# A change to a kernel

A Trainium2 kernel in raw Bass. Each change is traced through the code before it is run; then its result is given, and at the end why.

## The inputs

From the reference program:

~~~python
kernel_name = 'mk_macaron_d1_jaxref_r8_aa1f4d'
~~~

The reference program's inputs, by name, type and shape:

~~~text
L0_attn_x: float32 [4, 512, 256]
L0_attn_W_in: float32 [256, 256]
L0_attn_W_out: float32 [256, 256]
L0_attn_log_A: float32 [32, 8]
L0_attn_W_dt: float32 [32, 256]
L0_attn_b_dt: float32 [32]
L0_ffn_gate_w: float32 [16, 256]
L0_ffn_gate_b: float32 [16]
L0_ffn_w1_shared: float32 [256, 176]
L0_ffn_w2_shared: float32 [176, 256]
L0_ffn_w3_shared: float32 [256, 176]
L0_ffn_w1_routed: float32 [16, 256, 176]
L0_ffn_w2_routed: float32 [16, 176, 256]
L0_ffn_w3_routed: float32 [16, 256, 176]
~~~

## The kernel

This version passes the check below. Parts that the changes do not touch are left out, as marked.

~~~python
import concourse.bass as bass
from concourse import mybir
from contextlib import ExitStack
import numpy as np
B, T, D = 4, 512, 256
H = 176
NE, TOPK = 16, 4
HEADS = 32
P = 128
N = B * T
NT = N // P
DC = D // P
HC = H // 2
HB = H - P
HD = P + 64
NSLOT_MAX = (N * TOPK + NE * (P - 1)) // P
UN = 4
NS = NSLOT_MAX
NT_TE = -(-NS // UN) * UN
STEPS = NT + NS
LAG_X, LAG_H, LAG_T, LAG_Y = 0, 1, 2, 4
PE_UN = 2 * UN
NHD = 4
DVE_UP = (0, 1, 2, 3, 15)
POOL_UP = tuple(e for e in range(NE) if e not in DVE_UP)
SH_ENDS, SH_ALL = 10, NT + 1
CHAIN_HIGHS = {2: (7, 8), 3: (9, 10), 4: (11, 12), 5: (13,), 6: (14,)}
TERMS = TOPK + 1
LOADS_AFTER = (1, 4, 7, 10, 13)
EPS = 1e-5
W13 = DC * 2 * H
W2C = 2 * D
WE = W13 + W2C
GS = 2 * H + NE
WSH = DC * GS + W2C
MCH = 256
NMC = N // MCH
MT = MCH // P
M_LAG = 4
MAMBA_E = 12
MW = 3 * DC * D
UP_AGAIN = [sum(e >= MAMBA_E for e in u) for u in (DVE_UP, POOL_UP)]
SET_SIGMOID, SET_SQRT, SET_LN_EXP, SET_SILU = 2, 3, 6, 18
C_ID, C_TOK, C_IE, C_J128, C_ONE, C_GB, C_MB = 0, 128, 144, 160, 176, 177, 193
NCST = C_MB + 4
H_TRI, H_ONE, H_I128, H_INS = 0, 128, 256, 384
NHCST = 384 + NT_TE
def build(nc, x_d, w13r_d, w2r_d, w13s_d, w2s_d, wm_d, cst_d, hcst_d, out_d):
    f32, f32r, f16, i32, u32 = (mybir.dt.float32, mybir.dt.float32r, mybir.dt.float16,
                                mybir.dt.int32, mybir.dt.uint32)
    ALU = mybir.AluOpType
    ACT = mybir.ActivationFunctionType
    AX = mybir.AxisListType
    ds = bass.ds
    ctx = ExitStack()
    with ctx:
        def sb(name, shape, dt=f32):
            return ctx.enter_context(nc.sbuf_tensor(name, shape, dt))
        def sem(name):
            return ctx.enter_context(nc.semaphore(name))
        xn_dram = nc.dram_tensor("xn_scratch", (N, D), f32, kind="Internal").ap()
        sh_dram = nc.dram_tensor("shared_scratch", (N, D), f32, kind="Internal").ap()
        ys_dram = nc.dram_tensor("ys_scratch", (NS * P, D), f32, kind="Internal").ap()
        w_base = -(-nc.sbuf_base // 32) * 32
        w_routed = sb("w_routed", [P, NE, 2, WE], f32r)
        w_shared = sb("w_shared", [P, 2, WSH], f32r)
        raw_routed = [nc.alloc_sbuf_tensor_at(f"raw_routed{g}", [P, 2, 2, WE], f32, offset=w_base + g * 4 * WE * 4)
                      for g in range(NE // 2)]
        raw_shared = nc.alloc_sbuf_tensor_at("raw_shared", [P, 2, WSH], f32, offset=w_base + NE * 2 * WE * 4)
        mroom = nc.alloc_sbuf_tensor_at("mamba_room", [P, (NE - MAMBA_E) * 2 * WE], f32, offset=w_base + MAMBA_E * 2 * WE * 4)
        stage = [sb("stage0", [P, WSH]), sb("stage1", [P, WE])]
        xres = sb("xres", [P, NT, D])
        ring_r = sb("ring_r", [P, 2048], f32r)
        ring_f = sb("ring_f", [P, 2048])
        xT = [[ring_r[:, (b * 2 + h) * 256:(b * 2 + h + 1) * 256] for h in range(2)] for b in range(2)]
        hT = [[ring_r[:, 1024 + (b * 2 + h) * 256:1024 + (b * 2 + h + 1) * 256] for h in range(2)] for b in range(2)]
        xg = [ring_f[:, k * D:(k + 1) * D] for k in range(UN)]
        hid = [ring_f[:, 1024 + b * 2 * P:1024 + (b + 1) * 2 * P] for b in range(2)]
        up = [stage[1][:, 512 + b * H:512 + (b + 1) * H] for b in range(2)]
        yb = [ring_f[:, 1536 + b * D:1536 + (b + 1) * D] for b in range(2)]
        ring_h = ring_f[:, :].bitcast(f16)
        oh = ring_h[:, 2048:3072].rearrange("p (t k e) -> p t k e", t=NT, k=TOPK)
        prod = ring_f[:, 0:1024].rearrange("p (t k e) -> p t k e", t=NT, k=TOPK)
        pickA = [ring_h[:, b * 512:(b + 1) * 512].rearrange("p (k s) -> p k s", k=TOPK) for b in range(3)]
        picks = ([ring_h[:, 1536 + b * TOPK * NS:1536 + (b + 1) * TOPK * NS] for b in range(4)]
                 + [stage[0][:, 336 + b * TOPK * NS // 2:336 + (b + 1) * TOPK * NS // 2].bitcast(f16) for b in range(2)])
        pickB, pickS = ([picks[b].rearrange("p (k s) -> p k s", k=TOPK) for b in (h, h + 2, 4 + h)] for h in range(2))
        cst = sb("cst", [P, NCST])
        hcst = sb("hcst", [P, NHCST], f16)
        ident = cst[:, C_ID:C_ID + P]
        w2_shared = raw_shared[0:HC, 1, DC * GS:WSH]
        sh_out = [ring_f[:, 1536 + b * D:1536 + (b + 1) * D] for b in range(2)]
        hTs = [raw_shared[:, 0, DC * GS + b * 256:DC * GS + (b + 1) * 256] for b in range(2)] + [stage[1][:, 512:768]]
        lg = sb("lg", [P, NT, NE])
        lg_room = lg[:, :, :].rearrange("p t e -> p (t e)")
        stats = lg_room[:, 0:NT * 6].rearrange("p (t s) -> p t s", s=6)
        mv = lg_room[:, NT * 6:NT * 8].rearrange("p (t s) -> p t s", s=2)
        veps = lg_room[:, NT * 8:NT * 9]
        ntmp = lg_room[:, NT * 9:NT * 10]
        rstd = sb("rstd", [P, NT])
        nmr = sb("nmr", [P, NT])
        rt = [stage[0], stage[1]]
        si = sb("si", [P, NT * TOPK], i32)
        wk = sb("wk", [P, NT * TOPK])
        te = sb("te", [1, NT_TE], i32)
        tokidx = sb("tokidx", [P, NS], i32)
        nega = sb("nega", [P, DC])
        r0 = lambda a, b: rt[0][:, a:b]
        r1 = lambda a, b: rt[1][:, a:b]
        v8 = r0(0, 128).rearrange("p (t k) -> p t k", k=8)
        i8 = r0(128, 256).bitcast(u32).rearrange("p (t k) -> p t k", k=8)
        wsum = r0(320, 336)
        rawlg = r1(0, 256)
        gsum = r1(0, 256)
        gexc = r1(256, 512)
        cmpj = r1(768, 1024)
        ntl = r1(1040, 1056)
        tbx = r1(1072, 1088)
        off = r1(1088, 1104)
        ctd = r1(1104, 1120)
        teq = r1(1128, 1128 + NT_TE // 2).bitcast(f16)
        m_w = [stage[0][:, 0:512], stage[0][:, 512:1024], stage[1][:, 0:512]]
        m_xT = [mroom[:, b * 512:(b + 1) * 512] for b in range(2)]
        m_xp = mroom[:, 1024:1536]
        m_xn = [mroom[:, 1536 + b * 512:2048 + b * 512].rearrange("p (t d) -> p t d", t=MT) for b in range(2)]
        m_y = [mroom[:, 2560 + b * 512:3072 + b * 512] for b in range(2)]
        cg = [mroom[:, 3584 + b * TERMS * D:3584 + (b + 1) * TERMS * D].rearrange("p (k d) -> p k d", k=TERMS) for b in range(4)]
        xT4 = [[ring_r[:, (b * 2 + h) * 256:(b * 2 + h + 1) * 256] for h in range(2)] for b in range(4)]
        e15 = raw_routed[NE // 2 - 1][:, 1, :, :].rearrange("p h w -> p (h w)")
# ... lines 130 to 135 left out
        pb = [ctx.enter_context(nc.psum_tensor(f"bank{i}", [P, 512], f32)) for i in range(8)]
        q_xT, q_xp, q_z, q_y = pb[0:2], pb[2:5], pb[5:7], pb[7]
        p_xT, p_h, p_hT, p_y = pb[0:2], pb[2:4], pb[4:6], pb[6:8]
        p_xA, p_hA = pb[0:2] + pb[6:8], pb[2:6]
        p_hS, p_yS = [pb[7], pb[2], pb[4], pb[5]], [pb[6], pb[3]]
        p_sig, p_exc, p_slot = pb[1][:, 256:512], pb[1][:, 256:512], pb[1][:, 0:256]
        p_if4, p_rw = pb[1][:, 0:64], pb[1][:, 64:80]
        p_cnt, p_ntl, p_ctl = pb[1][:, 128:144], pb[1][:, 144:160], pb[1][:, 160:176]
        p_ctc = pb[1][:, 176:177]
        p_slotf, p_si, p_loi, p_hii = (pb[0][:, k * 64:(k + 1) * 64] for k in range(4))
        p_si, p_loi, p_hii = p_si.bitcast(i32), p_loi.bitcast(i32), p_hii.bitcast(i32)
        p_pre, p_tot, p_tok, p_te = (pb[0][:, 0:NT * NE], pb[0][:, NT * NE:2 * NT * NE], pb[1][:, 0:NS],
                                     pb[1][0:1, 128:128 + NT_TE])
        s_cst = sem("constants_loaded")
        s_hcst = sem("half_constants_loaded")
        s_x = [sem(f"x_loaded{i}") for i in range(4)]
        s_wsh = sem("shared_up_loaded")
        s_wsd = sem("shared_down_loaded")
        s_cs = [sem(f"shared_fetched{b}") for b in range(4)]
        s_sw = [sem(f"shared_written{b}") for b in range(2)]
        s_hs = sem("shared_hidden_turned")
# ... lines 157 to 182 left out
        s_y = sem("y_sums")
        s_yo = sem("y_out")
        s_yw = [sem(f"y_written{b}") for b in range(2)]
        s_sig = sem("sigmoid_ready")
# ... lines 187 to 189 left out
        s_pkb = sem("pick_tiles_ready")
        s_pka = sem("pick_slots_ready")
        s_pkd = sem("picks_used")
        s_te = sem("tile_ends_ready")
        s_ted = sem("tile_experts_summed")
        s_rt = sem("tile_experts_ready")
        s_ti = sem("token_indices_ready")
        s_cg = [[sem(f"combine_gathered{b}_{q}") for q in range(TOPK)] for b in range(4)]
        s_cd = sem("combined")
        s_dv = sem("dve_chain")
        s_fin = sem("layer_done")
        s_out = sem("out_written")
        m_s = {n: sem("m_" + n) for n in ("var", "ln", "r0", "scale", "xn", "xt", "xin", "xp", "xps", "z",
                                          "abs", "relu", "exp", "log", "sp", "a", "scan", "y", "res", "neg")}
        def tiles_of(k, ring):
            return -(-(NS - k) // ring)
        def highs(f, e):
            return e - NHD + 1 if f == 0 else NE - NHD + e - MAMBA_E + 1
        def term(f, t, q):
            pair = f * NT * TERMS + (t // 2) * 2 * TERMS
            return pair + (t % 2 * TERMS + q if tile_by_tile(f, t // 2) else 2 * q + t % 2) + 1
        def tile_by_tile(f, pair):
            return f == 1 or pair == NT // 2 - 1
        def staggered(stages):
            for s in range(NMC + M_LAG):
                for lag, stage_of in stages:
                    if 0 <= s - lag < NMC:
                        stage_of(s - lag)
        block = ctx.enter_context(nc.Block())
        def step(i, c, count, stages):
            for lag, stage in stages:
                if isinstance(i, int) and not 0 <= c - lag < count:
                    continue
                stage(i, c - lag)
# ... lines 224 to 234 left out
        def picked(t):
            return SH_ENDS + (t + 1) * (SH_ALL - SH_ENDS) // NT
        @block.sync
        def _(sp):
# ... lines 239 to 246 left out
            def load_experts(g):
                e = slice(2 * g, 2 * g + 2)
                sp.dma_start(raw_routed[g][:, :, 1, 0:W13], w13r_d[e].rearrange("e p c -> p e c")).then_inc(s_we[g], 16)
                sp.dma_start(raw_routed[g][:, :, 1, W13:WE], w2r_d[e].rearrange("e p c -> p e c")
                             ).then_inc(s_we[g], 16)
            def load_late(e):
                lo = raw_routed[e // 2][:, e % 2, 1, :]
                sp.dma_start(lo[:, 0:W13], w13r_d[e]).then_inc(s_wf[e - MAMBA_E], 16)
                sp.dma_start(lo[:, W13:WE], w2r_d[e]).then_inc(s_wf[e - MAMBA_E], 16)
            def xn_out(f, t):
                sp.wait_ge(s_xn, f * NT + t + 1)
                sp.dma_start(xn_dram[t * P:(t + 1) * P, :], xg[t % UN]).then_inc(s_xw[t % UN], 16)
            def y_out(f, i, c):
                j = i * UN + c
                sp.wait_ge(s_yo, f * STEPS + NT + j + 1)
                sp.dma_start(ys_dram[ds(j * P, P), :], yb[c % 2]).then_inc(s_yw[c % 2], 16)
            def shared_out(f, t):
                sp.wait_ge(s_yo, f * STEPS + t + 1)
                sp.dma_start(sh_dram[t * P:(t + 1) * P, :], sh_out[t % 2]).then_inc(s_sw[t % 2], 16)
            def shared_in(f, t):
                if t >= 4:
                    sp.wait_ge(s_cd, term(f, t - 4, TERMS - 1))
                sp.dma_start(cg[t % 4][:, TOPK, :], sh_dram[t * P:(t + 1) * P, :]).then_inc(s_cs[t % 4], 16)
            for f in range(2):
                if f == 1:
                    sp.wait_ge(m_s["res"], NMC)
                for t in range(NT):
                    xn_out(f, t)
                    if f == 0 and t in LOADS_AFTER:
                        load_experts(LOADS_AFTER.index(t))
                if f == 0:
                    load_experts(len(LOADS_AFTER))
                for e in range(MAMBA_E, NE - 1):
                    load_late(e)
                for t in range(6):
                    shared_out(f, t)
                sp.wait_ge(s_ht, f * STEPS + 8)
                load_late(NE - 1)
                for t in range(6, NT):
                    shared_out(f, t)
                for k in range(UN):
                    y_out(f, 0, k)
                if f == 0:
                    sp.wait_ge(s_rt, 1)
                    sp.dma_start(stage[0][:, 0:1024], wm_d[:, 0:1024]).then_inc(s_wm, 16)
                    sp.dma_start(stage[1][:, 0:512], wm_d[:, 1024:MW]).then_inc(s_wm, 16)
                with sp.Fori(1, NS // UN) as i:
                    for k in range(UN):
                        y_out(f, i, k)
                for j in range(NS // UN * UN, NS):
                    y_out(f, 0, j)
                for b in range(2):
                    sp.wait_ge(s_sw[b], 16 * (NT // 2) * (f + 1))
                for t in range(NT if f == 0 else 4):
                    shared_in(f, t)
            o_v = out_d.rearrange("(t p) d -> p t d", p=P)
            for t in range(NT):
                sp.wait_ge(s_cd, term(1, t, TERMS - 1))
                sp.dma_start(o_v[:, t:t + 1, :], xres[:, t:t + 1, :]).then_inc(s_out, 16)
                if t + 4 < NT:
                    shared_in(1, t + 4)
            sp.wait_ge(s_out, 16 * NT)
        @block.gpsimd
        def _(pool):
            def low(e, rows, cols):
                return pool.tensor_tensor(w_routed[0:rows, e, 1, cols], raw_routed[e // 2][0:rows, e % 2, 1, cols],
                                          w_routed[0:rows, e, 0, cols].bitcast(f32), ALU.subtract)
            def low_expert(f, e):
                if f == 0 and e < NHD:
                    pool.wait_ge(s_whd, e + 1)
                else:
                    pool.wait_ge(s_whi, highs(f, e))
                low(e, P, slice(W13, WE)).then_inc(s_wlo, 1)
                if e in POOL_UP:
                    low(e, P, slice(0, W13)).then_inc(s_wlo, 1)
            def norm(f, t):
                if f == 0 and t in (0, 4):
                    pool.wait_ge(s_nm, t // 4 + 1)
                if f == 1 and t == 0:
                    pool.wait_ge(s_nm, 3)
                if f == 1 or t >= UN:
                    pool.wait_ge(s_xt, f * STEPS + t - UN + 1)
                    pool.wait_ge(s_xw[t % UN], 16 * (f * (NT // UN) + t // UN))
                pool.tensor_scalar(xg[t % UN], xres[:, t, :], rstd[:, t:t + 1], nmr[:, t:t + 1], ALU.mult, ALU.add
                                   ).then_inc(s_xn, 1)
            def gather(f, j):
                if j >= UN:
                    pool.wait_ge(s_xt, f * STEPS + NT + j - UN + 1)
                pool.indirect_dma_start(xg[j % UN], None, xn_dram,
                                        bass.IndirectOffsetOnAxis(ap=tokidx[:, j:j + 1], axis=0)
                                        ).then_inc(s_g[j % UN], 16)
            def combine(f, t):
                if t >= 4:
                    pool.wait_ge(s_cd, term(f, t - 4, TERMS - 1))
                for q in range(TOPK):
                    n = t * TOPK + q
                    pool.indirect_dma_start(cg[t % 4][:, q, :], None, ys_dram,
                                            bass.IndirectOffsetOnAxis(ap=si[:, n:n + 1], axis=0)
                                            ).then_inc(s_cg[t % 4][q], 16)
            for f in range(2):
                for t in range(NT):
                    norm(f, t)
                for e in range(0 if f == 0 else MAMBA_E, NE):
                    low_expert(f, e)
                pool.wait_ge(s_ti, f + 1)
                for k in range(UN):
                    pool.wait_ge(s_xw[k], 16 * (NT // UN) * (f + 1))
                for j in range(NS):
                    gather(f, j)
                for b in range(2):
                    pool.wait_ge(s_yw[b], 16 * tiles_of(b, 2) * (f + 1))
                for t in range(NT):
                    combine(f, t)
        @block.scalar
        def _(act):
            def table(n):
                act.add_instruction(mybir.InstLoadActFuncSet(
                    name=nc.get_next_instruction_name(), act_func_set_id=n, engine=mybir.EngineType.Activation))
            def high_up(f, e):
                if e < MAMBA_E:
                    act.wait_ge(s_we[e // 2], 32)
                else:
                    act.wait_ge(s_wf[e - MAMBA_E], 32 * (f + 1))
                if e == NE - 1:
                    act.wait_ge(s_ht, f * STEPS + NT - 2)
                act.activation(w_routed[:, e, 0, 0:W13], raw_routed[e // 2][:, e % 2, 1, 0:W13], ACT.Copy)
            def high_down(e):
                act.activation(w_routed[:, e, 0, W13:WE], raw_routed[e // 2][:, e % 2, 1, W13:WE], ACT.Copy
                               ).then_inc(s_whi, 1)
            def high_expert(f, e):
                high_up(f, e)
                high_down(e)
            def deviation(n, tt):
                act.wait_ge(s_ln, n + 1)
                act.activation(rstd[:, tt], rstd[:, tt], ACT.Sqrt).then_inc(s_sd, 1)
            def act_x(base):
                def stage(i, c):
                    n, b = base + i * UN + c, c % 2
                    act.wait_ge(s_xt, n + 1)
                    act.wait_ge(s_h, n - 1)
                    act.activation(xT[b][0], p_xT[b][:, 0:DC * P], ACT.Copy).then_inc(s_xhi, 1)
                return stage
            def act_ht(base):
                def stage(i, c):
                    n, b = base + i * UN + c, c % 2
                    act.wait_ge(s_ht, n + 1)
                    act.wait_ge(s_y, n - 1)
                    act.activation(hT[b][0], p_hT[b][:, 0:2 * P], ACT.Copy).then_inc(s_hhi, 1)
                return stage
            def act_first(base):
                def stage(i, c):
                    n, b = base + i * UN + c, c % 2
                    act.wait_ge(s_h, n + 1)
                    act.wait_ge(s_ht, n - 1)
                    act.activation(up[b], p_h[b][:, H:2 * H], ACT.Copy).then_inc(s_a, 1)
                return stage
            def act_slot_out(f, base):
                def stage(i, c):
                    b = c % 2
                    act.wait_ge(s_y, base + i * UN + c + 1)
                    if not (isinstance(i, int) and i * UN + c < 2):
                        act.wait_ge(s_yw[b], 16 * (f * tiles_of(b, 2) + i * (UN // 2) + c // 2))
                    act.activation(yb[b], p_y[b][:, 0:D], ACT.Copy).then_inc(s_yo, 1)
                return stage
            def act_silu(base):
                def stage(i, c):
                    act.wait_ge(s_m, base + i * UN + c + 1)
                    act.activation(hid[c % 2][:, 0:HD + HB], hid[c % 2][:, 0:HD + HB], ACT.Silu).then_inc(s_s, 1)
                return stage
            def xs_high(f, t):
                act.wait_ge(s_xt, f * STEPS + t + 1)
                if t >= 4:
                    act.wait_ge(s_h, f * STEPS + t - 3)
                act.activation(xT4[t % 4][0], p_xA[t % 4][:, 0:DC * P], ACT.Copy).then_inc(s_xhi, 1)
            def silu(f, t):
                act.wait_ge(s_h, f * STEPS + t + 1)
                act.activation(hidk[t], p_hA[t % 4][:, 0:H], ACT.Silu).then_inc(s_a, 1)
            def logits(f, t):
                act.wait_ge(s_h, f * STEPS + t + 1)
                act.activation(rawlg[:, t * NE:(t + 1) * NE], p_hA[t % 4][:, 2 * H:GS], ACT.Copy).then_inc(s_lg, 1)
            def copy_hidden(f, n):
                act.wait_ge(s_ht, f * STEPS + n + 1)
                if n >= 3:
                    act.wait_ge(s_y, f * STEPS + n - 2)
                act.activation(hTs[n % 3][0:HC, :], p_hS[n % 4][0:HC, 0:2 * P], ACT.Copy).then_inc(s_hs, 1)
            def evict(f, t):
                act.wait_ge(s_y, f * STEPS + t + 1)
                if t >= 2:
                    act.wait_ge(s_sw[t % 2], 16 * (f * (NT // 2) + t // 2))
                act.activation(sh_out[t % 2], p_yS[t % 2][:, 0:D], ACT.Copy, scale=0.5).then_inc(s_yo, 1)
            def shared_step(f, n):
                if n < NT:
                    copy_hidden(f, n)
                evict(f, n - 2)
            def scale_pick(f, t):
                act.wait_ge(s_pkb, f * NT + t + 1)
                if t >= 3:
                    act.wait_ge(s_pkd, f * NT + t - 2)
                act.activation(pickS[t % 3], pickB[t % 3], ACT.Copy, scale=cst[:, C_TOK + t:C_TOK + t + 1]
                               ).then_inc(s_pk, 1)
            table(SET_SQRT)
            for f in range(2):
# ... lines 449 to 499 left out
                if f == 0:
                    act.wait_ge(s_y, STEPS)
                    table(SET_LN_EXP)
                    act.activation(nega[:, :], cst[:, C_MB:C_MB + DC], ACT.Exp).then_inc(m_s["neg"], 1)
                    act.wait_ge(m_s["neg"], 1)
                    act.activation(nega[:, :], nega[:, :], ACT.Copy, scale=-1.0).then_inc(m_s["neg"], 1)
                    act.wait_ge(m_s["neg"], 2)
                    def root(c):
                        tt = slice(c * MT, (c + 1) * MT)
                        act.wait_ge(m_s["var"], c + 1)
                        act.activation(rstd[:, tt], veps[:, tt], ACT.Ln).then_inc(m_s["ln"], 1)
                        act.wait_ge(m_s["ln"], c + 1)
                        act.activation(rstd[:, tt], rstd[:, tt], ACT.Exp, scale=-0.5).then_inc(m_s["r0"], 1)
# ... lines 513 to 521 left out
                    def x_in(c):
                        act.wait_ge(m_s["xt"], c + 1)
                        if c >= 2:
                            act.wait_ge(m_s["xp"], c - 1)
                        act.activation(m_xT[c % 2], q_xT[c % 2][:, :], ACT.Copy).then_inc(m_s["xin"], 1)
                    def xp_in(c):
                        act.wait_ge(m_s["xp"], c + 1)
                        if c >= 1:
                            act.wait_ge(m_s["z"], c)
                        act.activation(m_xp, q_xp[c % 3][:, :], ACT.Copy).then_inc(m_s["xps"], 1)
                    def logarithm(c):
                        b = c % 2
# ... lines 534 to 546 left out
                    def decay(c):
                        act.wait_ge(m_s["sp"], c + 1)
                        for q in range(DC):
                            qs = slice(q * MCH, (q + 1) * MCH)
                            last = act.activation(m_t[c % 2][:, qs], m_t[c % 2][:, qs], ACT.Exp,
                                                  scale=nega[:, q:q + 1])
                        last.then_inc(m_s["a"], 1)
# ... lines 554 to 556 left out
        def _(dve):
            chain = [0]
            def link(ins):
                chain[0] += 1
                ins.then_inc(s_dv, 1)
                dve.wait_ge(s_dv, chain[0])
            def mark(ins):
                chain[0] += 1
                ins.then_inc(s_dv, 1)
                return chain[0]
            def statistics(t):
                return dve.bn_stats(stats[:, t, :], xres[:, t, :])
            def variances(first, end):
                for t in range(first, end):
                    last = dve.bn_aggr(mv[:, t, :], stats[:, t, :])
                link(last)
                dve.tensor_scalar(rstd[:, first:end], mv[:, first:end, 1], EPS, None, ALU.add).then_inc(s_ln, 1)
            def scales(n, first, end):
                tt = slice(first, end)
                dve.wait_ge(s_sd, n + 1)
                link(dve.reciprocal(rstd[:, tt], rstd[:, tt]))
                dve.scalar_tensor_tensor(nmr[:, tt], mv[:, tt, 0], -1.0, rstd[:, tt], ALU.mult, ALU.mult
                                         ).then_inc(s_nm, 1)
            def dve_x(base):
                def stage(i, c):
                    b = c % 2
                    dve.wait_ge(s_xhi, base + i * UN + c + 1)
                    dve.tensor_tensor(xT[b][1], p_xT[b][:, 0:DC * P], xT[b][0].bitcast(f32),
                                      ALU.subtract).then_inc(s_xlo, 1)
                return stage
            def dve_ht(f):
                def stage(i, c):
                    b = c % 2
                    dve.wait_ge(s_hhi, f * NS + i * UN + c + 1)
                    dve.tensor_tensor(hT[b][1][:, 0:P], p_hT[b][:, 0:P], hT[b][0][:, 0:P].bitcast(f32), ALU.subtract)
                    rest = hT[b][0][64:P, P:2 * P]
                    dve.tensor_tensor(rest, p_hT[b][64:P, P:2 * P], rest.bitcast(f32), ALU.subtract).then_inc(s_hlo, 1)
                return stage
            def dve_product(base):
                def stage(i, c):
                    b = c % 2
                    dve.wait_ge(s_a, base + i * UN + c + 1)
                    dve.tensor_tensor(hid[b][:, HD:HD + HB], p_h[b][:, P:H], up[b][:, P:H], ALU.mult)
                    dve.tensor_tensor(hid[b][:, 0:H], p_h[b][:, 0:H], up[b], ALU.mult).then_inc(s_m, 1)
                return stage
            def xs_low(f, t):
                dve.wait_ge(s_xhi, f * STEPS + t + 1)
                dve.tensor_tensor(xT4[t % 4][1], p_xA[t % 4][:, 0:DC * P], xT4[t % 4][0].bitcast(f32), ALU.subtract
                                  ).then_inc(s_xlo, 1)
            def product(f, t):
                dve.wait_ge(s_a, f * STEPS + t + 1)
                dve.tensor_tensor(hidk[t], p_hA[t % 4][:, H:2 * H], hidk[t], ALU.mult).then_inc(s_m, 1)
            def high_expert(e):
                dve.wait_ge(s_we[e // 2], 32)
                dve.tensor_copy(w_routed[:, e, 0, 0:W13], raw_routed[e // 2][:, e % 2, 1, 0:W13])
                dve.tensor_copy(w_routed[:, e, 0, W13:WE], raw_routed[e // 2][:, e % 2, 1, W13:WE]
                                ).then_inc(s_whd, 1)
            def low_up(f, e):
                if f == 0 and e < NHD:
                    dve.wait_ge(s_whd, e + 1)
                else:
                    dve.wait_ge(s_whi, highs(f, e))
                up = slice(0, W13)
                dve.tensor_tensor(w_routed[:, e, 1, up], raw_routed[e // 2][:, e % 2, 1, up],
                                  w_routed[:, e, 0, up].bitcast(f32), ALU.subtract).then_inc(s_wla, 1)
# ... lines 622 to 642 left out
            def route_weights(f):
                v4 = v8[:, :, 0:TOPK]
                link(dve.tensor_reduce(wsum, v4, AX.X, ALU.add))
                link(dve.reciprocal(p_rw, wsum))
                dve.scalar_tensor_tensor(wk[:, :].rearrange("p (t k) -> p t k", k=TOPK), v4, 0.5,
                                         p_rw.unsqueeze(2).broadcast_to((P, NT, TOPK)), ALU.mult, ALU.mult)
            def route_slots(f):
# ... lines 650 to 673 left out
                for k in range(UN):
                    dve.wait_ge(s_xw[k], 16 * (NT // UN) * (f + 1))
                link(dve.tensor_tensor(prod, oh, sl.unsqueeze(2).broadcast_to((P, NT, TOPK, NE)), ALU.mult))
                link(dve.tensor_reduce(p_slotf, prod.rearrange("p t k e -> p (t k) e"), AX.X, ALU.add))
                dve.tensor_copy(si[:, :], p_slotf).then_inc(s_te, 1)
                link(dve.tensor_copy(p_si, p_slotf))
                dve.tensor_single_scalar(p_loi, p_si, P - 1, ALU.bitwise_and)
                link(dve.tensor_single_scalar(p_hii, p_si, 7, ALU.logical_shift_right))
            def pick(f, t):
                if t >= 3:
                    dve.wait_ge(s_pkd, f * NT + t - 2)
                q = slice(t * TOPK, (t + 1) * TOPK)
                dve.tensor_tensor(pickB[t % 3], hcst[:, H_INS:H_INS + NS].unsqueeze(1).broadcast_to((P, TOPK, NS)),
                                  p_hii[:, q].unsqueeze(2).broadcast_to((P, TOPK, NS)), ALU.is_equal).then_inc(s_pkb, 1)
                dve.tensor_tensor(pickA[t % 3], hcst[:, H_I128:H_I128 + P].unsqueeze(1).broadcast_to((P, TOPK, P)),
                                  p_loi[:, q].unsqueeze(2).broadcast_to((P, TOPK, P)), ALU.is_equal).then_inc(s_pka, 1)
            def route_end(f):
                dve.wait_ge(s_ted, f + 1)
                dve.wait_ge(s_pkd, (f + 1) * NT)
                dve.tensor_copy(tokidx[:, :], p_tok).then_inc(s_ti, 1)
                dve.tensor_scalar(te[:, :], p_te, float(NE - 1), None, ALU.min).then_inc(s_rt, 1)
                for b in range(2):
                    dve.memset(hid[b][:, H:HD], 0.0)
                    dve.memset(hid[b][:, HD + HB:2 * P], 0.0)
            def combine(f, i, c):
                def add(q, b):
                    t = i * 4 + 2 * c + b
                    xr = xres[:, ds(t, 1), :].rearrange("p o d -> p (o d)")
                    buf = cg[2 * c + b]
                    if q:
                        pair = f * NT * TERMS + (i * 2 + c) * 2 * TERMS
                        dve.wait_ge(s_cd, pair + (b * TERMS + q if by_tile else 2 * (q - 1) + b + 1))
                    if q == 0:
                        dve.wait_ge(s_cs[2 * c + b], 16 * (f * (NT // 4) + i + 1))
                        dve.tensor_tensor(xr, xr, buf[:, TOPK, :], ALU.add).then_inc(s_cd, 1)
                    else:
                        dve.wait_ge(s_cg[2 * c + b][q - 1], 16 * (f * (NT // 4) + i + 1))
                        dve.scalar_tensor_tensor(xr, buf[:, q - 1, :], wk[:, ds(t * TOPK + q - 1, 1)], xr,
                                                 ALU.mult, ALU.add).then_inc(s_cd, 1)
                by_tile = f == 1 or tile_by_tile(f, i * 2 + c)
                if by_tile:
                    for b in range(2):
                        for q in range(TERMS):
                            add(q, b)
                else:
                    for b in range(2):
                        dve.wait_ge(s_cg[2 * c + b][TOPK - 1], 16 * (f * (NT // 4) + i + 1))
                    for q in range(TERMS):
                        for b in range(2):
                            add(q, b)
            def quarter(q):
                dve.wait_ge(s_x[q], 16)
                for t in range(4 * q, 4 * q + 4):
                    last = statistics(t)
                return last
            def shared_up():
                dve.wait_ge(s_shi, 1)
                up = slice(0, DC * GS)
                dve.tensor_tensor(w_shared[:, 1, up], raw_shared[:, 1, up], w_shared[:, 0, up].bitcast(f32),
                                  ALU.subtract).then_inc(s_slo, 1)
            for f in range(2):
                base = f * STEPS
                if f == 0:
                    link(quarter(0))
                    variances(0, 4)
                    scales(0, 0, 4)
# ... lines 740 to 774 left out
                else:
                    newton = [0]
                    def combined(c):
# ... lines 778 to 785 left out
                        tt = slice(c * MT, (c + 1) * MT)
                        dve.tensor_scalar(veps[:, tt], mv[:, tt, 1], EPS, None, ALU.add).then_inc(m_s["var"], 1)
                    def newton_step(n):
                        def stage_of(c):
# ... lines 790 to 807 left out
                    def softplus(c):
                        dve.wait_ge(m_s["log"], c + 1)
                        dve.tensor_tensor(m_t[c % 2], m_t[c % 2], m_r[c % 2], ALU.add).then_inc(m_s["sp"], 1)
                    def scan(c):
                        dve.wait_ge(m_s["a"], c + 1)
# ... lines 813 to 822 left out
                    def residual(c):
                        dve.wait_ge(m_s["y"], c + 1)
                        xr = xres[:, c * MT:(c + 1) * MT, :]
                        dve.tensor_tensor(xr, xr, q_y[:, :].rearrange("p (t d) -> p t d", t=MT), ALU.add
                                          ).then_inc(m_s["res"], 1)
                    def next_statistics(c):
                        dve.wait_ge(m_s["res"], c + 1)
                        for t in range(c * MT, (c + 1) * MT):
                            last = statistics(t)
                        if c == NMC - 1:
                            link(last)
# ... lines 834 to 839 left out
        def _(pe):
            def mm3(out, pairs):
                terms = [(a, b) for (a0, a1, b0, b1) in pairs for a, b in ((a0, b0), (a1, b0), (a0, b1))]
                for q, (a, b) in enumerate(terms):
                    last = pe.matmul(out, a, b, start=(q == 0), stop=(q == len(terms) - 1))
                return last
            e_reg = [[pe.alloc_register(f"expert{g}_{k}") for k in range(UN)] for g in range(2)]
            def pe_experts(i, c):
                if c % UN == 0:
                    pe.reg_load(e_reg[c // UN % 2], te[0:1, ds(i * PE_UN + c, UN)])
            def routed_weights(c):
                e = pe.snap(e_reg[c // UN % 2][c % UN], min_val=0, max_val=NE - 1)
                return lambda rows, h, a, m: w_routed[0:rows, ds(e, 1), h, a:a + m]
            def pe_x(f, base):
                def stage(i, c):
                    b, k = c % 2, c % UN
                    pe.wait_ge(s_g[k], 16 * (f * tiles_of(k, UN) + i * (PE_UN // UN) + c // UN + 1))
                    if isinstance(i, int) and c < 2:
                        pe.wait_ge(s_xlo, base + c - 1)
                    for q in range(DC):
                        last = pe.transpose(p_xT[b][:, q * P:(q + 1) * P], xg[k][:, q * P:(q + 1) * P], ident)
                    last.then_inc(s_xt, 1)
                return stage
            def pe_hidden(base):
                def stage(i, c):
                    n, b = base + i * PE_UN + c, c % 2
                    w = routed_weights(c)
                    pe.wait_ge(s_xlo, n + 1)
                    if isinstance(i, int) and c < 2:
                        pe.wait_ge(s_m, n - 1)
                    mm3(p_h[b][:, 0:2 * H], [(xT[b][0][:, q * P:(q + 1) * P], xT[b][1][:, q * P:(q + 1) * P],
                                              w(P, 0, q * 2 * H, 2 * H), w(P, 1, q * 2 * H, 2 * H)) for q in range(DC)]
                        ).then_inc(s_h, 1)
                return stage
            def pe_out(f, base):
                def stage(i, c):
                    n, b = base + i * PE_UN + c, c % 2
                    w = routed_weights(c)
                    pe.wait_ge(s_hlo, f * NS + i * PE_UN + c + 1)
                    pe.wait_ge(s_yo, n - 1)
                    hi, lo = hT[b]
                    for q, (a, v) in enumerate([(hi[:, 0:P], w(P, 0, W13, D)),
                                                (lo[:, 0:P], w(P, 0, W13, D)),
                                                (hi[:, 0:P], w(P, 1, W13, D)),
                                                (hi[:, P:2 * P], w(P, 0, W13 + D, D)),
                                                (hi[:, P:2 * P], w(P, 1, W13 + D, D))]):
                        last = pe.matmul(p_y[b][:, 0:D], a, v, start=(q == 0), stop=(q == 4))
                    last.then_inc(s_y, 1)
                return stage
            def pe_ht(f, base):
                def stage(i, c):
                    n, b = base + i * PE_UN + c, c % 2
                    pe.wait_ge(s_s, f * NS + i * PE_UN + c + 1)
                    if f == 1 and isinstance(i, int) and c < 2:
                        pe.wait_ge(s_hlo, NS + c - 1)
                    pe.transpose(p_hT[b][:, 0:P], hid[b][:, 0:P], ident)
                    pe.transpose(p_hT[b][:, P:2 * P], hid[b][:, P:2 * P], ident
                                 ).then_inc(s_ht, 1)
                return stage
            def turn_x(f, t):
                pe.wait_ge(s_xn, f * NT + t + 1)
                if t >= 4:
                    pe.wait_ge(s_xlo, f * STEPS + t - 3)
                for q in range(DC):
                    last = pe.transpose(p_xA[t % 4][:, q * P:(q + 1) * P], xg[t % UN][:, q * P:(q + 1) * P], ident)
                last.then_inc(s_xt, 1)
            def hidden(f, t):
                pe.wait_ge(s_xlo, f * STEPS + t + 1)
                if t >= 4:
                    pe.wait_ge(s_m, f * STEPS + t - 3)
                    pe.wait_ge(s_lg, f * NT + t - 3)
                b = t % 4
# ... lines 912 to 914 left out
            def turn_hidden(f, n):
                if n == 0:
                    pe.wait_ge(s_xlo, f * STEPS + NT)
                if n < 4:
                    pe.wait_ge(s_m, f * STEPS + (1, 13, 15, 16)[n])
                else:
                    pe.wait_ge(s_hs, f * NT + n - 3)
# ... lines 922 to 924 left out
            def shared_out(f, t):
                pe.wait_ge(s_hs, f * NT + t + 1)
                if t == 1:
                    pe.wait_ge(s_m, f * STEPS + NT - 2)
                if t >= 2:
                    pe.wait_ge(s_yo, f * STEPS + t - 1)
                if f == 0 and t == 0:
                    pe.wait_ge(s_wsd, 16)
                for q in range(2):
                    last = pe.matmul(p_yS[t % 2][:, 0:D], hTs[t % 3][0:HC, q * P:(q + 1) * P],
                                     w2_shared[:, q * D:(q + 1) * D], start=(q == 0), stop=(q == 1))
                last.then_inc(s_y, 1)
            def shared_step(f, n):
                if n < NT:
                    turn_hidden(f, n)
                shared_out(f, n - 1)
# ... lines 941 to 947 left out
                last.then_inc(s_cum, 1)
            def tile_experts(f):
                pe.wait_ge(s_te, f + 1)
                pe.matmul(p_te, hcst[0:NE, H_ONE:H_ONE + 1], teq[0:NE, :], start=True, stop=True).then_inc(s_ted, 1)
            def pick(f, t):
                pe.wait_ge(s_pka, f * NT + t + 1)
                pe.wait_ge(s_pk, f * NT + t + 1)
                for k in range(TOPK):
                    last = pe.matmul(p_tok, pickA[t % 3][:, k, :], pickS[t % 3][:, k, :],
                                     start=(t == 0 and k == 0), stop=(t == NT - 1 and k == TOPK - 1))
                last.then_inc(s_pkd, 1)
            pe.wait_ge(s_cst, 16)
            for f in range(2):
                base = f * STEPS
                for s in range(NT + 2):
                    if s < NT:
                        turn_x(f, s)
                    if f == 0 and s == 2:
                        pe.wait_ge(s_slo, 1)
                    if s >= 2:
# ... lines 968 to 977 left out
                for t in range(NT):
                    pick(f, t)
                    for n in range(picked(t - 1), picked(t)):
                        shared_step(f, n)
                pe.wait_ge(s_yo, base + NT)
                pe.wait_ge(s_rt, f + 1)
                pe.wait_ge(s_wla, len(DVE_UP) + f * UP_AGAIN[0])
# ... lines 985 to 999 left out
                    def by_channel(out, m, src):
                        for e in range(DC):
                            for q in range(DC):
                                last = pe.matmul(out[:, e * MCH:(e + 1) * MCH],
                                                 m_w[m][:, q * D + e * P:q * D + (e + 1) * P],
                                                 src[:, q * MCH:(q + 1) * MCH], start=(q == 0), stop=(q == DC - 1))
                        return last
                    def inputs(c):
                        pe.wait_ge(m_s["xin"], c + 1)
                        if c >= 3:
                            pe.wait_ge(m_s["scan"], c - 2)
                        by_channel(q_xp[c % 3], 0, m_xT[c % 2]).then_inc(m_s["xp"], 1)
                    def step_sizes(c):
                        pe.wait_ge(m_s["xps"], c + 1)
                        if c >= 2:
                            pe.wait_ge(m_s["abs"], c - 1)
                        by_channel(q_z[c % 2], 1, m_xp).then_inc(m_s["z"], 1)
# ... lines 1017 to 1021 left out
                            for q in range(DC):
                                last = pe.matmul(q_y[:, u * D:(u + 1) * D],
                                                 m_y[c % 2][:, q * MCH + u * P:q * MCH + (u + 1) * P],
                                                 m_w[2][:, q * D:(q + 1) * D], start=(q == 0), stop=(q == DC - 1))
                        last.then_inc(m_s["y"], 1)
                    staggered([(2, inputs), (2, step_sizes), (1, turn), (3, outputs)])
def _constants():
    c = np.zeros((P, NCST), np.float32)
    c[:, C_ID:C_ID + P] = np.eye(P)
    c[:, C_TOK:C_TOK + NT] = np.arange(NT)[None, :] * P + np.arange(P)[:, None]
    c[:, C_IE:C_IE + NE] = np.arange(NE)
    c[:, C_J128:C_J128 + 16] = np.arange(16) * P
    c[:, C_ONE] = 1.0
    h = np.zeros((P, NHCST), np.float16)
    h[:, H_TRI:H_TRI + P] = np.triu(np.ones((P, P)), 1)
    h[:, H_ONE:H_ONE + P] = 1.0
    h[:, H_I128:H_I128 + P] = np.arange(P)
    h[:, H_INS:H_INS + NT_TE] = np.arange(NT_TE)
    return c, h
def kernel(**inputs):
    import concourse.bacc as bacc
    from concourse.bass_utils import run_bass_kernel_spmd
    a = {k: np.asarray(v) for k, v in inputs.items()}
    w13 = np.concatenate([a["L0_ffn_w1_routed"], a["L0_ffn_w3_routed"]], axis=2)
    w13r = np.ascontiguousarray(w13.reshape(NE, DC, P, 2 * H).transpose(0, 2, 1, 3)).reshape(NE, P, W13)
    w2r = np.zeros((NE, P, 2, D), np.float32)
    w2r[:, :, 0] = a["L0_ffn_w2_routed"][:, 0:P]
    w2r[:, 0:HB, 1] = w2r[:, 64:64 + HB, 1] = a["L0_ffn_w2_routed"][:, P:H]
# ... lines 1050 to 1066 left out
    args = [nc.dram_tensor(k, v.shape, mybir.dt.from_np(v.dtype), kind="ExternalInput").ap()
            for k, v in arrays.items()]
    out = nc.dram_tensor("out", (N, D), mybir.dt.float32, kind="ExternalOutput").ap()
# ... lines 1070 to 1073 left out
~~~

## The check

Each version is built for the chip and then run in the instruction-level simulator with its race detector on. The run must end, and the outputs must be finite and agree with the reference within bounds. A version can fail by a data race, a semaphore race, a deadlock, NaN or inf, wrong values, a read of memory that it has not written, or a refusal by the build. The simulator fills memory that was never written with NaN and refuses most reads of bytes that still belong to an earlier tile.

## Change 1, to the kernel above

~~~diff
--- before.py
+++ after.py
@@ -26,6 +26,8 @@
 SH_ENDS, SH_ALL = 10, NT + 1
 CHAIN_HIGHS = {2: (7, 8), 3: (9, 10), 4: (11, 12), 5: (13,), 6: (14,)}
 TERMS = TOPK + 1
+SCATTER = (1,)
+LAG_S = 6
 LOADS_AFTER = (1, 4, 7, 10, 13)
 EPS = 1e-5
 W13 = DC * 2 * H
@@ -61,6 +63,7 @@
         xn_dram = nc.dram_tensor("xn_scratch", (N, D), f32, kind="Internal").ap()
         sh_dram = nc.dram_tensor("shared_scratch", (N, D), f32, kind="Internal").ap()
         ys_dram = nc.dram_tensor("ys_scratch", (NS * P, D), f32, kind="Internal").ap()
+        yt_dram = [nc.dram_tensor(f"token_rows{f}", (N * TOPK, D), f32, kind="Internal").ap() for f in range(2)]
         w_base = -(-nc.sbuf_base // 32) * 32
         w_routed = sb("w_routed", [P, NE, 2, WE], f32r)
         w_shared = sb("w_shared", [P, 2, WSH], f32r)
@@ -78,6 +81,7 @@
         hid = [ring_f[:, 1024 + b * 2 * P:1024 + (b + 1) * 2 * P] for b in range(2)]
         up = [stage[1][:, 512 + b * H:512 + (b + 1) * H] for b in range(2)]
         yb = [ring_f[:, 1536 + b * D:1536 + (b + 1) * D] for b in range(2)]
+        yb4 = yb + [stage[0][:, b * D:(b + 1) * D] for b in range(2)]
         ring_h = ring_f[:, :].bitcast(f16)
         oh = ring_h[:, 2048:3072].rearrange("p (t k e) -> p t k e", t=NT, k=TOPK)
         prod = ring_f[:, 0:1024].rearrange("p (t k e) -> p t k e", t=NT, k=TOPK)
@@ -104,12 +108,14 @@
         wk = sb("wk", [P, NT * TOPK])
         te = sb("te", [1, NT_TE], i32)
         tokidx = sb("tokidx", [P, NS], i32)
+        rowidx = sb("rowidx", [P, NS], i32)
         nega = sb("nega", [P, DC])
         r0 = lambda a, b: rt[0][:, a:b]
         r1 = lambda a, b: rt[1][:, a:b]
         v8 = r0(0, 128).rearrange("p (t k) -> p t k", k=8)
         i8 = r0(128, 256).bitcast(u32).rearrange("p (t k) -> p t k", k=8)
         wsum = r0(320, 336)
+        rowf = r1(880, 880 + NS)
         rawlg = r1(0, 256)
         gsum = r1(0, 256)
         gexc = r1(256, 512)
@@ -144,6 +150,7 @@
         p_ctc = pb[1][:, 176:177]
         p_slotf, p_si, p_loi, p_hii = (pb[0][:, k * 64:(k + 1) * 64] for k in range(4))
         p_si, p_loi, p_hii = p_si.bitcast(i32), p_loi.bitcast(i32), p_hii.bitcast(i32)
+        p_rank = [pb[1][:, 256 + b * NS:256 + (b + 1) * NS] for b in range(2)]
         p_pre, p_tot, p_tok, p_te = (pb[0][:, 0:NT * NE], pb[0][:, NT * NE:2 * NT * NE], pb[1][:, 0:NS],
                                      pb[1][0:1, 128:128 + NT_TE])
         s_cst = sem("constants_loaded")
@@ -196,6 +203,9 @@
         s_ti = sem("token_indices_ready")
         s_cg = [[sem(f"combine_gathered{b}_{q}") for q in range(TOPK)] for b in range(4)]
         s_cd = sem("combined")
+        s_ri = sem("row_indices_ready")
+        s_ysc = [sem(f"y_scattered{b}") for b in range(4)]
+        s_cr = [sem(f"token_rows_loaded{b}") for b in range(4)]
         s_dv = sem("dve_chain")
         s_fin = sem("layer_done")
         s_out = sem("out_written")
@@ -267,6 +277,10 @@
                 if t >= 4:
                     sp.wait_ge(s_cd, term(f, t - 4, TERMS - 1))
                 sp.dma_start(cg[t % 4][:, TOPK, :], sh_dram[t * P:(t + 1) * P, :]).then_inc(s_cs[t % 4], 16)
+            def rows_in(f, t):
+                if f in SCATTER:
+                    sp.dma_start(cg[t % 4][:, 0:TOPK, :], yt_dram[f][t * P * TOPK:(t + 1) * P * TOPK, :]
+                                 .rearrange("(p k) d -> p k d", k=TOPK)).then_inc(s_cr[t % 4], 16)
             for f in range(2):
                 if f == 1:
                     sp.wait_ge(m_s["res"], NMC)
@@ -284,27 +298,38 @@
                 load_late(NE - 1)
                 for t in range(6, NT):
                     shared_out(f, t)
-                for k in range(UN):
+                for k in range(UN if f not in SCATTER else 0):
                     y_out(f, 0, k)
                 if f == 0:
+                    if f in SCATTER:
+                        sp.wait_ge(s_yo, NT + NS)
+                        for b in range(4):
+                            sp.wait_ge(s_ysc[b], 16 * tiles_of(b, 4))
                     sp.wait_ge(s_rt, 1)
                     sp.dma_start(stage[0][:, 0:1024], wm_d[:, 0:1024]).then_inc(s_wm, 16)
                     sp.dma_start(stage[1][:, 0:512], wm_d[:, 1024:MW]).then_inc(s_wm, 16)
-                with sp.Fori(1, NS // UN) as i:
-                    for k in range(UN):
-                        y_out(f, i, k)
-                for j in range(NS // UN * UN, NS):
-                    y_out(f, 0, j)
+                if f not in SCATTER:
+                    with sp.Fori(1, NS // UN) as i:
+                        for k in range(UN):
+                            y_out(f, i, k)
+                    for j in range(NS // UN * UN, NS):
+                        y_out(f, 0, j)
                 for b in range(2):
                     sp.wait_ge(s_sw[b], 16 * (NT // 2) * (f + 1))
+                if f in SCATTER:
+                    sp.wait_ge(s_yo, (f + 1) * STEPS)
+                    for b in range(4):
+                        sp.wait_ge(s_ysc[b], 16 * tiles_of(b, 4) * (SCATTER.index(f) + 1))
                 for t in range(NT if f == 0 else 4):
                     shared_in(f, t)
+                    rows_in(f, t)
             o_v = out_d.rearrange("(t p) d -> p t d", p=P)
             for t in range(NT):
                 sp.wait_ge(s_cd, term(1, t, TERMS - 1))
                 sp.dma_start(o_v[:, t:t + 1, :], xres[:, t:t + 1, :]).then_inc(s_out, 16)
                 if t + 4 < NT:
                     shared_in(1, t + 4)
+                    rows_in(1, t + 4)
             sp.wait_ge(s_out, 16 * NT)
         @block.gpsimd
         def _(pool):
@@ -335,6 +360,11 @@
                 pool.indirect_dma_start(xg[j % UN], None, xn_dram,
                                         bass.IndirectOffsetOnAxis(ap=tokidx[:, j:j + 1], axis=0)
                                         ).then_inc(s_g[j % UN], 16)
+            def scatter(f, j):
+                pool.wait_ge(s_yo, f * STEPS + NT + j + 1)
+                pool.indirect_dma_start(yt_dram[f], bass.IndirectOffsetOnAxis(ap=rowidx[:, j:j + 1], axis=0),
+                                        yb4[j % 4], None, bounds_check=N * TOPK - 1, oob_is_err=False
+                                        ).then_inc(s_ysc[j % 4], 16)
             def combine(f, t):
                 if t >= 4:
                     pool.wait_ge(s_cd, term(f, t - 4, TERMS - 1))
@@ -351,6 +381,15 @@
                 pool.wait_ge(s_ti, f + 1)
                 for k in range(UN):
                     pool.wait_ge(s_xw[k], 16 * (NT // UN) * (f + 1))
+                if f in SCATTER:
+                    for j in range(NS + LAG_S):
+                        if j < NS:
+                            gather(f, j)
+                        if j == LAG_S:
+                            pool.wait_ge(s_ri, SCATTER.index(f) + 1)
+                        if j >= LAG_S:
+                            scatter(f, j - LAG_S)
+                    continue
                 for j in range(NS):
                     gather(f, j)
                 for b in range(2):
@@ -404,6 +443,11 @@
                 def stage(i, c):
                     b = c % 2
                     act.wait_ge(s_y, base + i * UN + c + 1)
+                    if f in SCATTER:
+                        if not (isinstance(i, int) and c < 4):
+                            act.wait_ge(s_ysc[c % 4], 16 * (SCATTER.index(f) * tiles_of(c % 4, 4) + i + c // 4))
+                        act.activation(yb4[c % 4], p_y[b][:, 0:D], ACT.Copy).then_inc(s_yo, 1)
+                        return
                     if not (isinstance(i, int) and i * UN + c < 2):
                         act.wait_ge(s_yw[b], 16 * (f * tiles_of(b, 2) + i * (UN // 2) + c // 2))
                     act.activation(yb[b], p_y[b][:, 0:D], ACT.Copy).then_inc(s_yo, 1)
@@ -690,8 +734,12 @@
             def route_end(f):
                 dve.wait_ge(s_ted, f + 1)
                 dve.wait_ge(s_pkd, (f + 1) * NT)
-                dve.tensor_copy(tokidx[:, :], p_tok).then_inc(s_ti, 1)
+                dve.tensor_scalar(tokidx[:, :], p_tok, -1.0, 0.0, ALU.add, ALU.max).then_inc(s_ti, 1)
                 dve.tensor_scalar(te[:, :], p_te, float(NE - 1), None, ALU.min).then_inc(s_rt, 1)
+                if f in SCATTER:
+                    link(dve.tensor_scalar(rowf, p_rank[0], -float(TOPK), None, ALU.add))
+                    link(dve.scalar_tensor_tensor(rowf, p_rank[1], 2.0, rowf, ALU.mult, ALU.add))
+                    dve.scalar_tensor_tensor(rowidx[:, :], p_tok, 4.0, rowf, ALU.mult, ALU.add).then_inc(s_ri, 1)
                 for b in range(2):
                     dve.memset(hid[b][:, H:HD], 0.0)
                     dve.memset(hid[b][:, HD + HB:2 * P], 0.0)
@@ -707,7 +755,10 @@
                         dve.wait_ge(s_cs[2 * c + b], 16 * (f * (NT // 4) + i + 1))
                         dve.tensor_tensor(xr, xr, buf[:, TOPK, :], ALU.add).then_inc(s_cd, 1)
                     else:
-                        dve.wait_ge(s_cg[2 * c + b][q - 1], 16 * (f * (NT // 4) + i + 1))
+                        if f not in SCATTER:
+                            dve.wait_ge(s_cg[2 * c + b][q - 1], 16 * (f * (NT // 4) + i + 1))
+                        elif q == 1:
+                            dve.wait_ge(s_cr[2 * c + b], 16 * (SCATTER.index(f) * (NT // 4) + i + 1))
                         dve.scalar_tensor_tensor(xr, buf[:, q - 1, :], wk[:, ds(t * TOPK + q - 1, 1)], xr,
                                                  ALU.mult, ALU.add).then_inc(s_cd, 1)
                 by_tile = f == 1 or tile_by_tile(f, i * 2 + c)
@@ -716,7 +767,7 @@
                         for q in range(TERMS):
                             add(q, b)
                 else:
-                    for b in range(2):
+                    for b in range(2 if f not in SCATTER else 0):
                         dve.wait_ge(s_cg[2 * c + b][TOPK - 1], 16 * (f * (NT // 4) + i + 1))
                     for q in range(TERMS):
                         for b in range(2):
@@ -954,7 +1005,11 @@
                 pe.wait_ge(s_pk, f * NT + t + 1)
                 for k in range(TOPK):
                     last = pe.matmul(p_tok, pickA[t % 3][:, k, :], pickS[t % 3][:, k, :],
-                                     start=(t == 0 and k == 0), stop=(t == NT - 1 and k == TOPK - 1))
+                                     start=(t == 0 and k == 0), stop=(t == NT - 1 and k == TOPK - 1 and f not in SCATTER))
+                if f in SCATTER:
+                    for k, bit in ((1, 0), (2, 1), (3, 0), (3, 1)):
+                        last = pe.matmul(p_rank[bit], pickA[t % 3][:, k, :], pickB[t % 3][:, k, :],
+                                         start=False, stop=(t == NT - 1 and k == 3 and bit == 1))
                 last.then_inc(s_pkd, 1)
             pe.wait_ge(s_cst, 16)
             for f in range(2):
@@ -1028,7 +1083,7 @@
 def _constants():
     c = np.zeros((P, NCST), np.float32)
     c[:, C_ID:C_ID + P] = np.eye(P)
-    c[:, C_TOK:C_TOK + NT] = np.arange(NT)[None, :] * P + np.arange(P)[:, None]
+    c[:, C_TOK:C_TOK + NT] = np.arange(NT)[None, :] * P + np.arange(P)[:, None] + 1
     c[:, C_IE:C_IE + NE] = np.arange(NE)
     c[:, C_J128:C_J128 + 16] = np.arange(16) * P
     c[:, C_ONE] = 1.0
~~~

### Trace

1. The hunks in order.
   - Constants `SCATTER = (1,)` and `LAG_S = 6`.
   - DRAM `yt_dram` is added, 8192 rows per layer half.
   - `yb4` adds stage[0] columns 0..511. `rowidx` [128,79] i32 is new. `rowf` is stage[1] columns 880..958.
   - `p_rank` is bank 1 columns 256..334 and 335..413.
   - Semaphores `s_ri`, `s_ysc[4]`, `s_cr[4]` are added.
   - SP: `rows_in` is added; `y_out` is skipped for f=1, with new waits.
   - Pool: `scatter` replaces `combine` for f=1, interleaved with the gathers.
   - ACT: `act_slot_out` gets a four-buffer branch.
   - DVE: `route_end` makes `tokidx` from token+1 and builds `rowidx`; `combine` waits on `s_cr`.
   - PE: `pick` adds rank matmuls and moves `stop`.
   - `C_TOK` gains 1.

2. Sizes. NS = 10224 // 128 = 79, STEPS = 95, NT_TE = 80. Printed SBUF per partition:
   - w_routed 155648, w_shared 9984, stages 9856, xres 16384, rings 16384: 208256.
   - cst 788, hcst 928, lg 1024, rstd and nmr 128, si and wk 512, te 320, tokidx 316, nega 8, rowidx 316: 4340.
   - The total is 212596, about 212640 if rounded to 32 each, against about 212,800. It fits by about 200 bytes. Lines 130 to 135 and the starting base are not visible.

3. Are the rank sums formed correctly? For t=0, k=0, `start=(t == 0 and k == 0)` writes 128 partitions of bank 1. The Trainium skill's PSUM page says such a matmul clears the written bits of the whole 2 KiB bank over those quadrants. The first rank matmul (k=1, bit 0) therefore overwrites, as does k=2, bit 1; both k=3 ones add. The shared steps interleaved with picks use banks 2 to 7, so none clears bank 1. `stop` moves to the last rank matmul. The sums come out as rank bit 0 and bit 1.

4. Are the new operands ready and protected? `pickB` is written before `pickA` on DVE, and PE waits `s_pka`. The reuse wait is `s_pkd`, now carried by the last rank matmul, so `pickB` stays until read.

5. Index arithmetic. `C_TOK` reaches 2048, which fp16 holds exactly. A filled slot gives p_tok = token+1, so tokidx = token. An empty one gives max(-1, 0) = 0, a valid row. Row = 4(token+1) + 2·bit1 + (bit0 − 4) = 4·token + rank. Each f=1 DVE instruction takes one PSUM tensor.

6. Empty slots give row -4. Does the scatter write there? The call has `bounds_check=N * TOPK - 1, oob_is_err=False`. The intent is a skip; how a negative index compares is not stated by the Trainium skill. This stays an unknown and not a finding. The 8192 filled slots cover every row of `yt_dram[1]` once, so `rows_in` reads no unwritten row and the scatters hold no valid duplicates.

7. The four output buffers. Tile j = 4i + c uses slot c%4 and waits for i + c//4 earlier scatters, which is j//4. For j=3 there is no wait; j=4 waits 16; j=78 (slot 2) waits 16·19. Negative c in a loop gives the same floor. At most one scatter per slot is in flight, so no other increment fills a wait. Final counts are 20, 20, 20, 19, and SP's wait uses `tiles_of(b, 4)`.

8. Does stage[0] 0..511 still hold something at tile 2? `v8`, `wsum` and the third pick buffers (336..651) lie there. The picks are done by `s_pkd`, which `route_end` awaits before `s_rt`. `route_weights` puts `p_rw` in bank 1 columns 64..79, under p_tok, so it belongs before the picks; its call is left out. The mamba weights there were consumed before f=1 started.

9. Can Pool deadlock? At j=6 it issues gather(6), waits `s_ri`, then scatter(0) waits `s_yo` 95+16+1. pe_out(0) belongs to step 4, needing gathers 0 to 4, all already issued. In the middle, scatter(34) follows gather(40), while PE needs gathers up to 38. At the end, scatter(78) follows gather(78), which is the last. ACT's wait for scatter n-4 lies behind gather n+2, whose `s_xt` need is tile n-2. The cycle does not close on the printed lines.

10. Combine loads. cg overlays late expert weights. SP waits `s_yo` 190 and every `s_ysc` before the first four `rows_in`, so PE has finished with those weights. Later `rows_in(1, t + 4)` follows the wait on `s_cd` of tile t's last term. DVE waits `s_cr` at q=1 before reading columns 0..3, and token p, rank k maps to row 4(128t+p)+k.

11. New reads in `route_end`: `rowf` reads `p_rank[0]`, then `p_rank[1]`, then `rowidx` reads `p_tok`. All follow `te ... .then_inc(s_rt, 1)`. Formerly every bank 1 read was before `s_rt`, which PE awaits. Can PE now overwrite p_tok too early? pe_x(1) transposes into `p_xT[1][:, 0:256]`, bank 1. Its printed waits are `s_g[1]` (gathers start after `s_ti`, not `s_ri`) and `s_xlo` at base + 0, already met before routed tile 0 if `base` is that tile's count. Neither orders it after `rowidx`.

12. What else could order it? PE waits `s_wla` at 6 for f=1, the count after DVE's `low_up(1, 15)`. If DVE issues that after `route_end`, the wait covers `rowidx`, since the DVE queue is strict FIFO. Or pe_hidden(0), waiting `s_xlo` base+1, may precede pe_x(1) in step 1; that increment also follows `rowidx` on DVE. Both orders (DVE lines 740-774 and PE lines 985-999) are left out. If neither holds, PE and DVE meet in bank 1. In time, the gather's roughly 2 µs exceeds three 79-column DVE instructions, so values would likely survive, but a race detector goes by order.

13. `rowf` in stage[1] 880..958: `up` ends at 864 and `teq` starts at 1128. `cmpj` (768..1023) shares those bytes, but is routing scratch that no printed line uses after the picks, and `link` orders the three instructions. No conflict shows.

14. Weighing: arithmetic, buffer counts and Pool order hold. The riskiest new access is the late bank 1 read by `rowidx`; the likely closing line is `pe.wait_ge(s_wla, len(DVE_UP) + f * UP_AGAIN[0])`, subject to unseen order. The negative empty-slot index is second. No printed line makes a failure certain, so the forecast leans to a pass, with a data race as the main alternative.

Verdict before the run: it passes the check (chance of passing: 60 in 100).

### Result

The version passed the check.

## Why change 1 passed

A near version failed with a data race:

~~~text
PsumBankConflict: PSUM bank conflict (core 0): PE WRITE(bank0) and the earlier DVE READ(bank0) both use PSUM bank 0, partitions 0-31, and nothing orders them: the earlier instruction is DVE instruction #898 and engine PE is only synchronized with DVE instructions through #894.
Prior Instruction I-3925 : DVE TensorTensor out=[dt.float16@ring_f_set+1024:[[4096, 128], [1, 512]]] in=[dt.float16@hcst_set+256:[[464, 128], [0, 4], [1, 128]], dt.int32@bank0_set+136:[[512, 128], [1, 4], [0, 128]]] op=AluOpType.is_equal  update:S[pick_slots_ready]++1
[cut]
~~~

From that version to this one (the hunks that bear on the fault; 2 others are left out):

~~~diff
--- before.py
+++ after.py
@@ -151,5 +151,5 @@
         p_slotf, p_si, p_loi, p_hii = (pb[0][:, k * 64:(k + 1) * 64] for k in range(4))
         p_si, p_loi, p_hii = p_si.bitcast(i32), p_loi.bitcast(i32), p_hii.bitcast(i32)
-        p_row = [pb[0][:, 256 + k * NS:256 + (k + 1) * NS] for k in range(3)] + [pb[1][:, 256:256 + NS]]
+        p_rank = [pb[1][:, 256 + b * NS:256 + (b + 1) * NS] for b in range(2)]
         p_pre, p_tot, p_tok, p_te = (pb[0][:, 0:NT * NE], pb[0][:, NT * NE:2 * NT * NE], pb[1][:, 0:NS],
                                      pb[1][0:1, 128:128 + NT_TE])
@@ -1008,8 +1006,9 @@
                 for k in range(TOPK):
                     last = pe.matmul(p_tok, pickA[t % 3][:, k, :], pickS[t % 3][:, k, :],
-                                     start=(t == 0 and k == 0), stop=(t == NT - 1 and k == TOPK - 1))
-                    if f in SCATTER:
-                        last = pe.matmul(p_row[k], pickA[t % 3][:, k, :], pickB[t % 3][:, k, :],
-                                         start=(t == 0), stop=(t == NT - 1))
+                                     start=(t == 0 and k == 0), stop=(t == NT - 1 and k == TOPK - 1 and f not in SCATTER))
+                if f in SCATTER:
+                    for k, bit in ((1, 0), (2, 1), (3, 0), (3, 1)):
+                        last = pe.matmul(p_rank[bit], pickA[t % 3][:, k, :], pickB[t % 3][:, k, :],
+                                         start=False, stop=(t == NT - 1 and k == 3 and bit == 1))
                 last.then_inc(s_pkd, 1)
             pe.wait_ge(s_cst, 16)
~~~

The easiest place to break is where PE accumulates the rank sums. While `pick` runs on DVE, it reads `p_hii` and `p_loi`, which lie in bank 0. This version puts `p_rank` at `pb[1][:, 256 + b * NS:256 + (b + 1) * NS]`, so PE's pick matmuls write only bank 1. DVE reads bank 1 in `route_end` after `dve.wait_ge(s_pkd, (f + 1) * NT)`.

The near version placed `p_row[0]` to `p_row[2]` in `pb[0]`. Its message names a DVE `is_equal` reading bank0+136. That is `p_loi` at 128 + 8, so pick tile 2. PE is synchronised only through #894. With two DVE instructions per tile, #894 is tile 0's `pickA`, so the PE write is likely the first `p_row` matmul of tile 0, running beside #898. Columns differ, but the PSUM page's rule is bank × quadrant: PE write against DVE read collides there.

The second guard is `start=False`. A start matmul clears written bits over the whole bank, as that page states. On the chip, the near version's `start=(t == 0)` on every `p_row[k]` would likely have made earlier groups, `p_tok` included, overwrite at tile 1 (not run). Among the pick matmuls here only `p_tok`'s first one clears, and disjoint columns then overwrite once and add.

The trace in hindsight. Step 3 carries most of it: one start clears bank 1, and the rank groups then overwrite and add. It did not ask which bank DVE reads during the picks, which is where the near version broke. Recounted and correct: 212596 bytes, 20/20/20/19 scatters, the wait of 16·19, and 6 on `s_wla`.

Step 6 left negative row -4 open; the simulator accepted it, the chip was not run. Steps 11 and 12 feared the late bank 1 read. The pass shows it is ordered in the run, but by which line is unseen; step 12 guessed. Step 2 and step 8 also leaned on left-out lines. Step 3 did not mention `tile_experts`, which also starts a group in bank 1; its call is not printed.

To carry over. When matmul outputs are added to an existing PSUM bank, list every other engine's reads and writes of that bank that nothing orders against them, in the same loop or outside it, whatever the columns, and check that, while groups there are open, only the first matmul in that bank and quadrant has start set.
